# A change to a kernel

A Trainium2 kernel in raw Bass. Each change is traced through the code before it is run; then its result is given, and at the end why.

## The inputs

From the reference program:

~~~python
kernel_name = 'mk_perceiver_d1_seqx_r4_8ad4e3'
~~~

The reference program's inputs, by name, type and shape:

~~~text
x: float32 [16, 64, 512]
ctx_512: float32 [16, 1024, 128]
L0_xattn_Wq: float32 [2048, 512]
L0_xattn_w_kc_q: float32 [16, 128, 384]
L0_xattn_w_kc_kv: float32 [16, 128, 128]
L0_xattn_W_qr: float32 [16, 384, 64]
L0_xattn_W_kr: float32 [16, 128, 64]
L0_xattn_Wo: float32 [512, 2048]
L0_attn_w_qkv: float32 [2560, 512]
L0_attn_w_o: float32 [512, 2048]
L0_ffn_gate_weight: float32 [16, 512]
L0_ffn_expert_bias: float32 [16]
L0_ffn_gate_proj: float32 [16, 256, 512]
L0_ffn_up_proj: float32 [16, 256, 512]
L0_ffn_down_proj: float32 [16, 512, 256]
L0_ffn_shared_gate: float32 [256, 512]
L0_ffn_shared_up: float32 [256, 512]
L0_ffn_shared_down: float32 [512, 256]
~~~

## The kernel

This version passes the check below. Parts that the changes do not touch are left out, as marked.

~~~python
from contextlib import ExitStack
import numpy as np
import concourse.bass as bass
from concourse import mybir
F32 = mybir.dt.float32
F32R = mybir.dt.float32r
ALU = mybir.AluOpType
ACT = mybir.ActivationFunctionType
AX = mybir.AxisListType
P = 128
B, S, D = 16, 64, 512
T = B * S
NT = T // P
KC = D // P
EPS = 1e-5
BANK = 512
L, DC, H, R, CQ = 1024, 128, 16, 64, 384
# ... lines 18 to 22 left out
W_A = W_KQ + W_QR + W_Q
W_B = W_KR + W_KV + W_O
HQ, HKV, DH = 32, 4, 64
REP = HQ // HKV
# ... lines 27 to 32 left out
WCH = 5
# ... lines 34 to 41 left out
NE, TOPK, NG, TOPG, I = 16, 4, 4, 2, 256
GS = NE // NG
SCALING = 2.5
NIT = I // P
# ... lines 46 to 62 left out
def f32(ap):
    return ap.bitcast(F32)
# ... lines 65 to 68 left out
def rope_kv(pool, keep, b, j):
# ... lines 70 to 76 left out
    for half in range(2):
        dst = kt.rearrange("p (l h a two) -> p l h a two", h=2, a=quarter, two=2)[:, :, half]
        src = kv.rearrange("p (l h a two) -> p l h a two", h=2, a=quarter, two=2)[:, :, 1 - half]
# ... lines 80 to 84 left out
def build_queries(nc, ctx, sem, t, keep):
    x_d, w_pairs, qe_d = t["x"], t["w_pairs"], t["qe"]
    ident, F, h1T, eps_pow = keep["ident"], keep["F"], keep["h1T"], keep["eps_pow"]
    def sb(name, shape, dt=F32):
        return ctx.enter_context(nc.sbuf_tensor(name, shape, dt))
    XP = 4
    T_AT, C_AT = 4, 6
    raw = [sb(f"wraw{j}", [P, W_A + W_B]) for j in range(2)]
# ... lines 93 to 108 left out
    psT = ctx.enter_context(nc.psum_tensor("psT", [P, BANK], F32))
# ... lines 110 to 130 left out
    def _(sp):
        for a in range(XP):
            part = slice(a * NT // XP, (a + 1) * NT // XP)
            sp.dma_start(x_all[:, part, :], x_d[part].rearrange("t p c -> p t c")).then_inc(x_in[a], 16)
        for j in range(2):
            sp.dma_start(raw[j][:], w_pairs[j]).then_inc(w_in[j], 16)
        sp.dma_start(keep["rope_tab"], t["rope_x"]).then_inc(keep["tab_in"], 16)
        sp.dma_start(keep["kv_raw"], t["ctx"][0]).then_inc(keep["kv_in"], 16)
        sp.sem_inc(stage_out, 32)
        def step(p, j, more):
            if more:
                sp.wait_ge(c_mm, p + 1)
                sp.wait_ge(wB_ready, p + 1)
                sp.dma_start(raw[j][:], w_pairs[p + 2]).then_inc(w_in[j], 16)
# ... lines 145 to 159 left out
    def _(pool):
# ... lines 161 to 168 left out
        def split_low(j, q):
            pool.wait_ge(wB_hi, q + 1)
            pool.tensor_tensor(WB[j].lo, raw[j][:, W_A:], f32(WB[j].hi), ALU.subtract).then_inc(wB_ready, 1)
        pool.sem_inc(keep["rope_done"], 1)
# ... lines 173 to 182 left out
    def _(act):
        def split_high(j, n):
            act.wait_ge(w_in[j], 16 * n)
            act.copy(WB[j].hi, raw[j][:, W_A:]).then_inc(wB_hi, 1)
# ... lines 187 to 227 left out
    def _(dve):
        dve.sem_inc(e_free, 2)
        dve.sem_inc(f_free, 2)
# ... lines 231 to 237 left out
        def norm(tt):
            if tt >= 2:
                dve.wait_ge(h1_turned, tt - 1)
            dve.tensor_scalar(h[tt % 2][:], x_all[:, tt, :], mv[:, tt, 0:1], rstd[:, tt:tt + 1],
                              ALU.subtract, ALU.mult).then_inc(h1_made, 1)
        def fold_c(q):
            dve.wait_ge(c_hi, q + 1)
            dve.tensor_tensor(C.lo[:].rearrange("p k m -> p (k m)"), psC[:],
                              f32(C.hi[:].rearrange("p k m -> p (k m)")), ALU.subtract).then_inc(c_ready, 1)
# ... lines 247 to 249 left out
        for tt in range(NT):
            dve.wait_ge(h1_hi, tt + 1)
            dst = slice(tt * P, (tt + 1) * P)
            dve.tensor_tensor(h1T.lo[:, :, dst], (psE if tt % 2 else psQ)[:, 0, :].rearrange("p (k t) -> p k t", k=KC),
                              f32(h1T.hi[:, :, dst]), ALU.subtract).then_inc(h1_lo, 1)
# ... lines 255 to 258 left out
        def step(p, ahead):
            for half in range(2):
                cols = slice(half * BANK, (half + 1) * BANK)
                dve.wait_ge(q_hi, 2 * p + half + 1)
                dve.tensor_tensor(Q.lo[:, cols], psQ[:, half], f32(Q.hi[:, cols]),
                                  ALU.subtract).then_inc(q_ready, 1)
            for jj in range(2):
                for half in range(2):
                    bs = slice(half * B // 2, (half + 1) * B // 2)
                    dve.wait_ge(e_hi, 4 * p + 2 * jj + half + 1)
                    dve.tensor_tensor(stage_w[:, 1, bs, jj, :], psE[:, half].rearrange("p (b s) -> p b s", s=S),
                                      f32(stage_w[:, 0, bs, jj, :]), ALU.subtract).then_inc(e_free, 1)
                if ahead and jj == 0:
                    fold_c(p + 1)
            for jj in range(2):
                dve.wait_ge(f_hi, 2 * p + jj + 1)
                dst = bass.ds(2 * p + jj, 1)
                dve.tensor_tensor(F.lo[:, dst, :], psF[:, jj:jj + 1], f32(F.hi[:, dst, :]),
                                  ALU.subtract).then_inc(f_free, 1)
# ... lines 278 to 283 left out
    def _(pe):
# ... lines 285 to 292 left out
        def fold_c(q, j):
            pe.wait_ge(t_ready, q + 1)
            for c in range(KC):
                for jj in range(2):
                    at = c * P + jj * R
                    last = pe.matmul(psC[:, at:at + R], wq(raw[j], jj, c), TW[:, jj, :], start=True, stop=True,
# ... lines 299 to 313 left out
        def step(p, j, ahead, n):
# ... lines 315 to 320 left out
            if ahead:
                fold_t(1 - j, n)
            pe.wait_ge(wB_ready, p + 1)
            for jj in range(2):
# ... lines 325 to 330 left out
                if ahead and jj == 0:
                    fold_c(p + 1, 1 - j)
            for jj in range(2):
                pe.wait_ge(f_free, 2 * p + jj + 1)
                kv, wo = W_KR + jj * DC, W_KR + W_KV + jj * D
                mm3(pe, psF[:, jj], WB[j].at(ALL, slice(kv, kv + DC)), WB[j].at(ALL, slice(wo, wo + D)),
# ... lines 337 to 351 left out
def turn_order(c, has_k):
    out = []
    for k in range(LT):
        out.append(("P", k))
        if c >= 2 and has_k and k in K_STEPS:
            out.append(("K", K_STEPS.index(k)))
        if k == R_STEP:
            out.append(("R", 0))
    return out
def turn_counts(has_k):
# ... lines 362 to 364 left out
            at[(c, *what)] = (len(at), split)
            split += what[0] != "R"
# ... lines 367 to 372 stand in the diff
    qe_d = t["qe"].rearrange("a b d p x -> b d a (p x)")
    def sb(name, shape, dt=F32):
        return ctx.enter_context(nc.sbuf_tensor(name, shape, dt))
# ... lines 376 to 385 left out
    XT, X1, HN = sb("x_tile", [P, D]), sb("x1_tile", [P, D]), sb("h2_tile", [P, D])
    H2 = sb("h2T_tile", [P, 2, D])
# ... lines 388 to 391 left out
    psS = [ctx.enter_context(nc.psum_tensor(f"psS{j}", [P, L], F32)) for j in range(2)]
    psT = [ctx.enter_context(nc.psum_tensor(f"psTr{j}", [P, BANK], F32)) for j in range(2)]
    psV = ctx.enter_context(nc.psum_tensor("psV", [P, BANK], F32))
    psX = ctx.enter_context(nc.psum_tensor("psX", [P, BANK], F32))
# ... lines 396 to 407 left out
    AT = {True: turn_counts(True), False: turn_counts(False)}
# ... lines 409 to 420 left out
    w_in, w_hi, w_ready = keep["wqkv_in"], keep["wqkv_hi"], keep["wqkv_ready"]
    block = ctx.enter_context(nc.Block())
    @block.sync
    def _(sp):
        for done in keep["cleared"]:
            sp.sem_clear(done)
# ... lines 427 to 431 left out
        def fill(r):
            sp.dma_start(t["xs_r"][r], t["zeros"]).then_inc(keep["fill_in"], 16)
        for j in range(2):
# ... lines 435 to 442 stand in the diff
                if not last:
                    sp.wait_ge(s_mm, RT * (HB * i + 3 + j))
                    load_qe(2 * i + 2 + j, j)
# ... lines 446 to 453 stand in the diff
        sp.wait_ge(turned, place(NT - 2, 2, "K", 1, True)[0])
        sp.wait_ge(kv_lo, B - 1)
# ... lines 456 to 460 left out
        for j in range(2):
            sp.wait_ge(w_ready, j + 1)
            sp.dma_start(keep["early"][j], t["w_qkv"][2 + j]).then_inc(w_in[2 + j], 16)
    @block.gpsimd
    def _(pool):
        pool.sem_inc(ct_lo, 1)
        def kv_low(b, j):
            pool.wait_ge(kv_hi, b + 1)
            pool.tensor_tensor(KV[j].lo.rearrange("p l d -> p (l d)"), kr[j],
                               f32(KV[j].hi.rearrange("p l d -> p (l d)")), ALU.subtract).then_inc(kv_lo, 1)
        def ctx_low(n, c):
            cols = (slice((c // 2) * H // 2, (c // 2 + 1) * H // 2), slice((c % 2) * S, (c % 2 + 1) * S))
            pool.wait_ge(ct_hi, n + 1)
            pool.tensor_tensor(CT.lo[:, cols[0], cols[1]], CX[:].rearrange("p (h s) -> p h s", s=S),
                               f32(CT.hi[:, cols[0], cols[1]]), ALU.subtract).then_inc(ct_lo, 1)
# ... lines 476 to 479 left out
        def iteration(i, first, last):
            for c in range(HB):
                n, j, hf, has_k, more = halves(i, c, last)
                if c == 3 and not first:
                    root(i - 1)
                if not (first and c == 0):
# ... lines 486 to 490 left out
                if c < 2 and not last:
                    if first:
# ... lines 493 to 501 left out
    def _(act):
        act.sem_inc(exp_done, 2)
        act.sem_inc(x1_out, 16)
        act.sem_inc(h2_out, 16)
# ... lines 506 to 532 left out
        def turned_k(slot, j, q, count):
            act.wait_ge(turned, count)
            act.copy(KT[j].hi[:, q * BANK:(q + 1) * BANK], psT[slot][:]).then_inc(turned_hi, 1)
# ... lines 536 to 542 left out
        def iteration(i, first, last):
            for c in range(HB):
                n, j, hf, has_k, more = halves(i, c, last)
                for k in range(LT):
                    g = place(i, c, "P", k, has_k)
                    slot = AT[has_k][(c, "P", k)][0] % 2
                    act.wait_ge(turned, g[0])
                    wait(act, pv_done, LT * n + k - PTN + 1 if k >= PTN else LT * n - LT + (LT - 2, LT - 1, LT - 3)[k] + 1)
                    act.copy(PT[k % PTN].hi[:], psT[slot][:]).then_inc(turned_hi, 1)
# ... lines 552 to 560 left out
                    if k == R_STEP:
                        g = place(i, c, "R", 0, has_k)
                        slot = AT[has_k][(c, "R", 0)][0] % 2
                        act.wait_ge(turned, g[0])
                        act.copy(RB[:], psT[slot][:]).then_inc(rows_made, 1)
# ... lines 566 to 582 left out
    def _(dve):
        dve.sem_inc(turned_free, 2)
        dve.sem_inc(cx_done, 1)
        dve.sem_inc(x1_made, 1)
        dve.sem_inc(h2_lo, 1)
# ... lines 588 to 591 left out
        def lo_part(hi_count, out, slot, hi):
            dve.wait_ge(turned_hi, hi_count)
            dve.tensor_tensor(out, psT[slot][:], f32(hi), ALU.subtract).then_inc(turned_free, 1)
# ... lines 595 to 602 left out
        def aggregate(tt):
            dve.wait_ge(ln2, 3 * tt + 1)
            dve.sem_inc(ln2_seen, 1)
# ... lines 606 to 609 left out
        def norm(tt):
            dve.wait_ge(rstd2, tt + 1)
            dve.tensor_scalar(HN[:], X1[:], mv[:, 0:1], rstd[:], ALU.subtract, ALU.mult).then_inc(h2_made, 1)
        def h2_low(tt):
            dve.wait_ge(h2_hi, tt + 1)
            dve.tensor_tensor(H2[:, 1, :].bitcast(F32R), psX[:], H2[:, 0, :], ALU.subtract).then_inc(h2_lo, 1)
        LN_STEPS = {(2, 4): residual, (2, 5): stats, (2, 6): aggregate, (2, 7): variance, (3, 0): norm}
        def wqkv_low(c):
            dve.wait_ge(w_hi, c + 1)
            dve.tensor_tensor(W[c].lo, keep["early"][c], f32(W[c].hi), ALU.subtract).then_inc(w_ready, 1)
# ... lines 620 to 654 left out
        for part in LN_STEPS.values():
# ... lines 656 to 658 left out
    def _(pe):
# ... lines 660 to 709 left out
        def iteration(i, first, last):
            for c in range(HB):
                n, j, hf, has_k, more = halves(i, c, last)
                for k in range(LT):
# ... lines 714 to 716 left out
                    if k % 2 == 0 and more:
                        if k == 0 and c == 0:
                            pe.wait_ge(turned_free, FIRST + 2 if first else place(i - 1, 3, "K", 1, True)[2])
# ... lines 720 to 724 left out
                    if c >= 2 and has_k and k in K_STEPS:
                        q = K_STEPS.index(k)
# ... lines 727 to 732 left out
                    heads = HEADS_AT[c].get(k, ()) if c == 3 or not first else ()
# ... lines 734 to 742 left out
                    if not first and (c, k) == TURN_H2_AT:
# ... lines 744 to 746 left out
        tiles(pe, iteration)
        project(NT - 1, range(H // 4, H))
        turn_h2(NT - 1)
# ... lines 750 to 756 stand in the diff
        return ctx.enter_context(nc.sbuf_tensor(name, shape, dt))
    ws = keep["ws"]
    W = [Shared(ws, c * WSZ, (KC, BANK)) for c in range(WCH)]
# ... lines 760 to 766 stand in the diff
    mask_f, mask = sb("mask_f", [P, BANK]), ws[:, AT_CONST:AT_CONST + BANK]
    ident_r = ws[:, AT_CONST + BANK:AT_CONST + BANK + P]
    HT = [shaped(ws[:, AT_KV + j * HTZ:AT_KV + (j + 1) * HTZ], (2, KC, P)) for j in range(2)]
    QR = sb("q_terms", [P, 2, BANK])
    KR = sb("k_terms", [P, 2, HKV * DH])
    QN, KN = sb("q_rope", [P, BANK]), sb("k_rope", [P, HKV * DH])
    QB = [sb(f"qT{j}", [P, REP, 2, S]) for j in range(2)]
    KB = [sb(f"kTs{j}", [P, HKV, S]) for j in range(2)]
    VB = [Shared(ws, AT_VB + j * VBZ, (2, HKV, 2, DH)) for j in range(2)]
# ... lines 776 to 781 left out
    psS = [ctx.enter_context(nc.psum_tensor(f"psSs{j}", [P, REP, S], F32)) for j in range(2)]
    psP = ctx.enter_context(nc.psum_tensor("psP", [P, REP // 2, P], F32))
    psQ = ctx.enter_context(nc.psum_tensor("psQs", [P, BANK], F32))
    psK = ctx.enter_context(nc.psum_tensor("psK", [P, BANK], F32))
    psT, psTk = (ctx.enter_context(nc.psum_tensor(n, [P, BANK], F32)) for n in ("psTq", "psTk"))
    psO = ctx.enter_context(nc.psum_tensor("psO", [P, BANK], F32))
    w_in = keep["wqkv_in"]
    tab_in = sem("tabs_in")
    ht_in, w_hi, w_ready = keep["ht_in"], keep["wqkv_hi"], keep["wqkv_ready"]
# ... lines 791 to 799 left out
    ao_out = keep["ao_out"]
    def order_k(tt):
        return (HKV + 1) * tt
    def order_q(tt, g):
        return (HKV + 1) * tt + g + 1
    def halves(ap):
        return ap.rearrange("p (h two x) -> p h two x", two=2, x=DH // 2)
    def plan(i, v, last):
# ... lines 808 to 813 stand in the diff
        with eng.Fori(1, NT // 2 - 1) as i:
            for v in range(GI):
                step(i, v, False)
        for v in range(GI):
            step(NT // 2 - 1, v, True)
    block = ctx.enter_context(nc.Block())
    @block.sync
    def _(sp):
# ... lines 822 to 833 stand in the diff
                    sp.wait_ge(ao_out[j], 16 * HKV)
                for j in range(2):
                    sp.dma_start(keep["early"][j].rearrange("p k c -> p (k c)"),
                                 t["ao"][j].rearrange("p h x -> p (h x)")).then_inc(keep["a_in"][j], 16)
            if g == 1 and ahead(GI):
                sp.wait_ge(q_mm, u + 3)
                if isinstance(u, int) and u == 1:
                    sp.wait_ge(keep["h2_out"], 16 * NT + 16)
                sp.dma_start(f32(HT[v // HKV]).rearrange("p a k x -> p a (k x)"),
# ... lines 843 to 851 stand in the diff
                         AO[j][:].rearrange("p (a x) -> p a x", x=P)).then_inc(ao_out[j], 16)
        turns(sp, step)
        store(NGRP - 1, NT - 1, HKV - 1, 1)
    @block.gpsimd
    def _(pool):
# ... lines 857 to 878 left out
        def step(i, v, last):
            u, tt, g, ahead = plan(i, v, last)
            if ahead(3):
# ... lines 882 to 895 stand in the diff
            pool.wait_ge(wo_in[c], 16)
            pool.tensor_copy(WO[c].hi, wo_raw[c]).then_inc(wo_hi, 1)
        turns(pool, step)
    @block.scalar
    def _(act):
        def high(c):
            act.wait_ge(w_in[c], 16)
            act.copy(W[c].hi, raw[c]).then_inc(w_hi, 1)
        def turned(order, dst, n):
            act.wait_ge(t_mm, order + 1)
            src = (psT if n == REP else psTk)[:, 0:n * DH].rearrange("p (h b s) -> p h b s", b=2, s=S)
            for a in range(2):
                for b in range(2):
                    rows = slice(b * DH, (b + 1) * DH)
                    to = dst[rows, a:n:2, b, :] if n == REP else dst[rows, a:n:2, :]
                    act.copy(to, src[a * DH:(a + 1) * DH, :, b, :]).then_inc(t_out, 1)
# ... lines 912 to 916 left out
        def v_high(tt, dst):
            act.wait_ge(k_terms, 3 * tt + 3)
            wait(act, pv_mm, HKV * (tt - 1))
            for b in range(2):
                v = psK[b * S:(b + 1) * S, HKV * DH:].rearrange("p (g x) -> p g x", x=DH)
                for a in range(2):
                    act.copy(dst.hi[a * S:(a + 1) * S, b, :, a, :], v).then_inc(v_hi, 1)
        def attn_out(u, i, v):
            act.wait_ge(pv_mm, u + 1)
            wait(act, ao_out[v % 2], 16 * (GI // 2 * i + v // 2))
# ... lines 927 to 933 left out
        turned(order_k(0), KB[0], HKV)
# ... lines 935 to 939 left out
        def step(i, v, last):
            u, tt, g, ahead = plan(i, v, last)
            if g == 1 and ahead(3):
                v_high(tt + 1, VB[1 - v // HKV])
            if ahead(2):
                if g == 2:
                    turned(order_k(tt + 1), KB[1 - v // HKV], HKV)
                turned(order_q(tt + (g + 2) // HKV, (g + 2) % HKV), QB[v % 2], REP)
# ... lines 948 to 950 left out
            if ahead(1):
                exps(u + 1, (v + 1) % 2)
            if isinstance(u, int) and u == 1:
                act.wait_ge(keep["h2_out"], 16 * NT + 16)
            if not (isinstance(u, int) and u == 0):
# ... lines 956 to 959 left out
    def _(dve):
        def terms(src, dst, rows, scaled, made):
            x, cs, sn = halves(src), halves(dst[:, 0]), halves(dst[:, 1])
# ... lines 963 to 973 left out
        def terms_q(u, src=psQ[:]):
# ... lines 975 to 977 left out
        def low(c):
            dve.wait_ge(w_hi, c + 1)
            dve.tensor_tensor(W[c].lo, raw[c], f32(W[c].hi), ALU.subtract).then_inc(w_ready, 1)
# ... lines 981 to 986 left out
        def v_low(tt, dst):
            dve.wait_ge(v_hi, 4 * tt + 4)
            for b in range(2):
                v = psK[b * S:(b + 1) * S, HKV * DH:].rearrange("p (g x) -> p g x", x=DH)
                for a in range(2):
                    rows = slice(a * S, (a + 1) * S)
                    dve.tensor_tensor(dst.lo[rows, b, :, a, :], v, f32(dst.hi[rows, b, :, a, :]),
                                      ALU.subtract).then_inc(v_lo, 1)
# ... lines 995 to 1006 left out
        def step(i, v, last):
            u, tt, g, ahead = plan(i, v, last)
# ... lines 1009 to 1015 left out
            dve.tensor_tensor(PT[v % 2].lo[:], psP[:], f32(PT[v % 2].hi[:]), ALU.subtract).then_inc(p_lo, 1)
            if last and v - 2 in WO_SPLIT:
                c = WO_SPLIT.index(v - 2)
                dve.wait_ge(wo_hi, c + 1)
                dve.tensor_tensor(WO[c].lo, wo_raw[c], f32(WO[c].hi), ALU.subtract).then_inc(wo_lo, 1)
# ... lines 1021 to 1024 left out
            if last and v == GI - 1:
                dve.wait_ge(wo_hi, HQ // 2 // KC + 1)
                dve.tensor_tensor(AS.lo, a_first, f32(AS.hi), ALU.subtract).then_inc(wo_lo, 1)
        turns(dve, step)
    @block.tensor
    def _(pe):
        def product(tt, j, n, c, out, made):
            pe.wait_ge(w_ready, c + 1)
# ... lines 1033 to 1044 left out
        def turn(dst, src, n, made, count, before):
            pe.wait_ge(made, count)
            wait(pe, t_out, before)
            for q in range(n // 2):
                last = pe.transpose(dst[:, q * P:(q + 1) * P], src[:, q * P:(q + 1) * P], ident[:])
            last.then_inc(t_mm, 1)
        def turn_k(tt):
            turn(psTk, KN, HKV, k_roped, tt + 1, 4 * order_k(tt - 1) + 4)
# ... lines 1053 to 1070 left out
        def values(u, tt, g, j, v_of):
# ... lines 1072 to 1074 left out
            for b in range(2):
                tokens = slice(b * S, (b + 1) * S)
                v = tuple(part[:, b, g].rearrange("p a d -> p (a d)") for part in (v_of.hi, v_of.lo))
# ... lines 1078 to 1090 left out
        def step(i, v, last):
            u, tt, g, ahead = plan(i, v, last)
            g1, kt1 = (g + 1) % HKV, (v + 1) // HKV % 2
            t3, g3 = tt + (g + 3) // HKV, (g + 3) % HKV
            j3, n3 = (v + 3) // HKV % 2, i + 1 + (v + 3) // GI
            if ahead(3):
# ... lines 1097 to 1099 left out
                pe.wait_ge(w_ready, g3 + 2)
                pe.wait_ge(ht_in[j3], 16 * n3)
            for k in range(KC):
                if ahead(3):
# ... lines 1104 to 1107 left out
                if ahead(1) and k == 0:
                    scores_mask(u + 1, tt + (g + 1) // HKV, g1, (v + 1) % 2)
                if ahead(1):
                    scores(g1, (v + 1) % 2, kt1, range(2 * k, 2 * k + 2))
            if ahead(2):
                if g == 2:
                    turn_k(tt + 1)
                turn_q(u + 2, tt + (g + 2) // HKV, (g + 2) % HKV)
            turn_probs(u, v % 2)
            if not (isinstance(u, int) and u == 0):
                values(u - 1, tt if g else tt - 1, (g - 1) % HKV, (v - 1) % 2, VB[(v - 1) // HKV % 2])
        turns(pe, step)
        values(NGRP - 1, NT - 1, HKV - 1, 1, VB[1])
SLOT = 2 * (2 * KC * I + NIT * D)
NSLOT = 5
# ... lines 1123 to 1132 stand in the diff
C_CNT = C_E + NE
C_STEP = C_CNT + NT
C_REAL = C_STEP + NE
C_END = C_REAL + NE
def _route_rows(bias):
    tri = (np.arange(NE)[None, :] < np.arange(NE)[:, None]).astype(np.float32)
    tri_g = (np.arange(NG)[None, :] < np.arange(NG)[:, None]).astype(np.float32)
    slot = np.arange(NE) % NSLOT
    step = np.where(np.arange(NE) == NE - 1, 0, np.where(slot == NSLOT - 1, 1 - NSLOT, 1)) * SLOT
# ... lines 1142 to 1145 left out
def build_moe(nc, ctx, sem, t, keep):
    ident, eps_pow = keep["ident"], keep["eps_pow"]
    a_in, fill_in = keep["a_in"], keep["fill_in"]
    nh = HQ // 2
    hh = nh // 2
    gu = 2 * KC * I
    wcol = gu + NIT * D
    def sb(name, shape, dt=F32):
        return ctx.enter_context(nc.sbuf_tensor(name, shape, dt))
    early, ahead = keep["early_all"], keep["ahead_all"]
    acc = sb("acc", [P, NT, D])
# ... lines 1157 to 1162 left out
    HN = sb("h3_rows", [P, HR, D])
# ... lines 1164 to 1198 left out
    pb = [ctx.enter_context(nc.psum_tensor(f"bank{j}", [P, BANK], F32)) for j in range(8)]
# ... lines 1200 to 1202 left out
    WO = [Shared(WS, c * WSZ, (KC, D)) for c in range(nh // KC)]
    a1 = 2 * nh * D
# ... lines 1205 to 1208 left out
    raw = [ahead[:, j * wcol:(j + 1) * wcol] for j in range(2)]
    shared = 3 * SLOT
    hd0 = 2 * SLOT
    Hd = [WS[:, hd0 + j * NIT * T:hd0 + (j + 1) * NIT * T].rearrange("p (i x) -> p i x", x=T) for j in range(2)]
# ... lines 1213 to 1215 left out
    XT = [tuple(part[:, j * KC:(j + 1) * KC, :] for part in (AS0.hi, AS0.lo)) for j in range(2)]
    ht = h3[1][:, KC - 1, :].rearrange("p (j a i x) -> p j a i x", j=2, a=2, i=NIT)
# ... lines 1218 to 1220 left out
    G = [ahead[:, j * BANK:(j + 1) * BANK] for j in range(2 * wcol // BANK)]
# ... lines 1222 to 1224 left out
    con_in, gate_in, raw_in = sem("con_in"), sem("gate_in3"), [sem(f"raw_in{j}") for j in range(2)]
    pool_in = [sem(f"pool_in{j}") for j in range(2)]
    a_hi, a_lo, proj_half = sem("a_hi"), sem("a_lo"), sem("proj_half")
    x2_made, ln3, ln3_seen, rstd3, h3_made = sem("x2_made"), sem("ln3"), sem("ln3_seen"), sem("rstd3"), sem("h3_made")
    h3_turned, h3_hi, h3_lo = sem("h3_turned"), sem("h3_hi"), sem("h3_lo")
    gate_hi, gate_lo, logit_mm, sig_made = sem("gate_hi"), sem("gate_lo"), sem("logit_mm"), sem("sig_made")
    route, sel_made, prefix_mm, pos_made = sem("route"), sem("sel_made"), sem("prefix_mm"), sem("pos_made")
# ... lines 1232 to 1238 stand in the diff
    x_in = [sem(f"xs_in{j}") for j in range(XR)]
    x_turned, xt_hi, xt_lo = sem("x_turned"), sem("xt_hi"), sem("xt_lo")
    g_mm, g_silu, g_prod = sem("g_mm"), sem("g_silu"), sem("g_prod")
# ... lines 1242 to 1245 left out
    M = 2 * NIT
    def turned_cols(tt):
        return slice(tt * P, (tt + 1) * P)
    block = ctx.enter_context(nc.Block())
    @block.sync
    def _(sp):
# ... lines 1252 to 1258 left out
        sp.dma_start(raw[0], t["w_exp"][0]).then_inc(raw_in[0], 16)
        sp.dma_start(raw[1], t["w_exp"][1]).then_inc(raw_in[1], 16)
        sp.dma_start(acc[:, NT // 2:, :], t["x1"][NT // 2:].rearrange("t p c -> p t c")).then_inc(x1_in[1], 16)
        for tt in range(2, NT):
            sp.wait_ge(a_lo, 2 * tt - 2)
            if tt == NT - 1:
                for j in range(2):
                    sp.wait_ge(keep["ao_out"][j], 16 * NGRP // 2)
            sp.dma_start(A[tt % 2], t["ao"][tt]).then_inc(a_in[tt % 2], 16)
            if tt == 4:
                sp.wait_ge(sh_lo, 1)
                sp.dma_start(raw[0], t["w_exp"][2]).then_inc(raw_in[0], 16)
# ... lines 1271 to 1273 left out
        def block_at(i):
            return sp.value_load(tab[0:1, 2 * NTILE + i:2 * NTILE + i + 1], min_val=0, max_val=NBLK - 1)
        def landed(i):
            sp.wait_ge(y_out[i % YR], 16 * (i // YR + 1))
            sp.sem_inc(y_landed, 1)
# ... lines 1279 to 1298 left out
    def _(pool):
        def ao_low(q):
            tt, hf = q // 2, q % 2
            pool.wait_ge(a_hi, q + 1)
            pool.tensor_tensor(AS[q][1], A[tt % 2][:, hf * hh:(hf + 1) * hh, :], f32(AS[q][0]),
                               ALU.subtract).then_inc(a_lo, 1)
# ... lines 1305 to 1309 left out
                pool.wait_ge(pos_made, tt + 1)
            pool.indirect_dma_start(rows, bass.IndirectOffsetOnAxis(ap=pos_i[:, tt, k:k + 1], axis=0),
                                    HN[:, tt % HR, :], None).then_inc(scattered[tt % HR], 16)
# ... lines 1313 to 1323 stand in the diff
        pool.wait_ge(fill_in, 16 * NBLK // NT)
        for tt in range(NT):
            root(tt)
# ... lines 1327 to 1335 left out
                scatter(tt - 2, 3)
        for tt in range(NT - 2, NT):
            for k in range(TOPK):
# ... lines 1339 to 1352 stand in the diff
                pool.wait_ge(d_mm, NT)
            else:
# ... lines 1355 to 1365 stand in the diff
            k, tt = g // NT, g % NT
            if tt == 0:
                e = NE - TOPK + k
                pool.wait_ge(y_landed, pool.value_load(cum_i[0:1, e:e + 1], min_val=1, max_val=NTILE + 1))
                pool.sem_inc(gather_free, 1)
# ... lines 1371 to 1377 left out
    def _(act):
# ... lines 1379 to 1389 left out
        act.sem_inc(a_hi, 1)
# ... lines 1391 to 1393 left out
        for tt in range(NT):
# ... lines 1395 to 1402 left out
            if tt == 1:
                act.wait_ge(raw_in[0], 16)
                act.wait_ge(proj_half, 1)
                act.copy(WS[:, shared:shared + wcol], raw[0]).then_inc(sh_hi, 1)
        h3_high(NT - 1)
        act.wait_ge(proj_half, 2 * NT)
        act.wait_ge(raw_in[1], 16)
        act.copy(WS[:, 0:wcol], raw[1]).then_inc(e0_hi, 1)
        sigmoid(NT - 1)
        for m in range(M):
            cols = slice(m // NIT * BANK, (m // NIT + 1) * BANK)
# ... lines 1414 to 1417 left out
            act.copy(Hd[0][:, m % NIT, cols], HF[m % 2]).then_inc(hid_hi, 1)
# ... lines 1419 to 1422 left out
        def silu(i):
            act.wait_ge(g_mm, i + 1)
            wait(act, g_prod, i - 1)
            act.activation(SG[i % 2][:, 0:I], psG[i % 2][:, 0:I], ACT.Silu).then_inc(g_silu, 1)
        def ht_high(i):
            act.wait_ge(h_turned, i + 1)
            wait(act, tile_done, i)
            act.copy(HT[i % 2][0], psHT[i % 2][:, 0:I].rearrange("p (k x) -> p k x", k=NIT)).then_inc(ht_hi, 1)
# ... lines 1431 to 1445 left out
    def _(dve):
# ... lines 1447 to 1454 left out
        def x2_stats(tt):
# ... lines 1456 to 1460 left out
            dve.sem_inc(ln3_seen, 1)
            dve.bn_stats(st[j][:], x2).then_inc(ln3, 1)
            dve.wait_ge(ln3, 3 * tt + 1)
            dve.sem_inc(ln3_seen, 1)
# ... lines 1465 to 1474 left out
        def h3_low(tt):
            dst = turned_cols(tt)
            dve.wait_ge(h3_hi, tt + 1)
            dve.tensor_tensor(h3[1][:, :, dst], psH[tt % 2][:].rearrange("p (k x) -> p k x", k=KC),
                              f32(h3[0][:, :, dst]), ALU.subtract).then_inc(h3_lo, 1)
# ... lines 1480 to 1522 left out
        def table_cols():
# ... lines 1524 to 1539 left out
            dve.sem_inc(cols_made, 1)
# ... lines 1541 to 1544 left out
        def sort_slots(step):
            big = [P, NT, TOPK, TOPK]
            src, dst = ((pos_all, pos_s), (cw, cw_s))[step > 5]
# ... lines 1548 to 1565 left out
        def hidden_low(m):
            cols = slice(m // NIT * BANK, (m // NIT + 1) * BANK)
            dve.wait_ge(hid_hi, m + 1)
            dve.tensor_tensor(Hd[1][:, m % NIT, cols], HF[m % 2], f32(Hd[0][:, m % NIT, cols]),
                              ALU.subtract).then_inc(hid_lo, 1)
        dve.sem_inc(tile_done, 1)
        dve.sem_inc(y_landed, 1)
        dve.wait_ge(gate_hi, 1)
        dve.tensor_tensor(gate.lo[:], gate_f[:], f32(gate.hi[:]), ALU.subtract).then_inc(gate_lo, 1)
        for j in range(2):
            dve.wait_ge(keep["ao_out"][j], 16 * NGRP // 2)
        free(dve.memset(seen[0][:], 0.0))
        dve.wait_ge(con_in, 64)
        for tt in range(NT):
# ... lines 1580 to 1590 left out
            if tt == 1:
                dve.wait_ge(sh_hi, 1)
                dve.tensor_tensor(WS[:, shared + wcol:shared + 2 * wcol], raw[0], f32(WS[:, shared:shared + wcol]),
                                  ALU.subtract).then_inc(sh_lo, 1)
        last = NT - 1
# ... lines 1596 to 1608 left out
        dve.tensor_tensor(WS[:, wcol:2 * wcol], raw[1], f32(WS[:, 0:wcol]), ALU.subtract).then_inc(e0_lo, 1)
# ... lines 1610 to 1617 left out
        def xt_low(i):
            dve.wait_ge(xt_hi, i + 1)
            dve.tensor_tensor(XT[i % 2][1], psXT[i % 2][:].rearrange("p (k x) -> p k x", k=KC), f32(XT[i % 2][0]),
                              ALU.subtract).then_inc(xt_lo, 1)
        def gated(i):
            dve.wait_ge(g_silu, i + 1)
            wait(dve, h_turned, i - 1)
            dve.tensor_tensor(HF[i % 2][:, 0:I], psG[i % 2][:, I:2 * I], SG[i % 2][:, 0:I], ALU.mult).then_inc(g_prod, 1)
        def ht_low(i):
            dve.wait_ge(ht_hi, i + 1)
            dve.tensor_tensor(HT[i % 2][1], psHT[i % 2][:, 0:I].rearrange("p (k x) -> p k x", k=NIT),
                              f32(HT[i % 2][0]), ALU.subtract).then_inc(ht_lo, 1)
# ... lines 1630 to 1651 left out
    def _(pe):
# ... lines 1653 to 1735 left out
        for tt in range(NT):
            if tt % (NT // 2) == 0:
                pe.wait_ge(hid_lo, (tt // (NT // 2) + 1) * NIT)
            wait(pe, acc_made, tt - 1)
            for k in range(NIT):
                cols = turned_cols(tt)
                last = mm3(pe, psD[tt % 2][:], (Hd[0][:, k, cols], Hd[1][:, k, cols]), shared_w(gu + k * D, D),
                           k == 0, k == NIT - 1)
# ... lines 1744 to 1746 left out
        def gate_up(i, off, ks):
# ... lines 1748 to 1752 left out
            for k in ks:
                w = tuple(WS[:, bass.ds(off + (part * wcol + k * 2 * I), 2 * I)] for part in range(2))
# ... lines 1755 to 1757 left out
        def turn_h(i):
            pe.wait_ge(g_prod, i + 1)
            wait(pe, ht_lo, i - 1)
            for k in range(NIT):
                last = pe.transpose(psHT[i % 2][:, k * P:(k + 1) * P], HF[i % 2][:, k * P:(k + 1) * P], ident[:])
            last.then_inc(h_turned, 1)
        def down(i, off):
# ... lines 1765 to 1768 left out
            for k in range(NIT):
                w = tuple(WS[:, bass.ds(off + (part * wcol + gu + k * D), D)] for part in range(2))
                last = mm3(pe, psD[i % 2][:], (HT[i % 2][0][:, k, :], HT[i % 2][1][:, k, :]), w, k == 0, k == NIT - 1)
            last.then_inc(tile_done, 1)
        before = None
        for i in range(NTILE):
            ready = pe.value_load(tab[0:1, i:i + 1], min_val=1, max_val=NE)
            off = pe.value_load(tab[0:1, NTILE + i:NTILE + i + 1], min_val=0, max_val=(NSLOT - 1) * SLOT)
            pe.wait_ge(w_ready, ready)
# ... lines 1778 to 1788 left out
def build(nc, t):
    outer = ExitStack()
    with outer:
        def sem(name):
            return outer.enter_context(nc.semaphore(name))
        first = ExitStack()
        def sem_first(name):
            keep["cleared"].append(first.enter_context(nc.semaphore(name)))
            return keep["cleared"][-1]
        ident = outer.enter_context(nc.sbuf_tensor("ident", [P, P], F32))
        eps_pow = outer.enter_context(nc.sbuf_tensor("eps_pow", [P, 1], F32))
        keep = {"ident": ident, "eps_pow": eps_pow, "cleared": []}
        early = outer.enter_context(nc.sbuf_tensor("early", [P, 4, LT * DC], F32))
        keep["ws"] = outer.enter_context(nc.sbuf_tensor("w_slots", [P, WS_ALL], F32R))
        keep["early_all"] = early[:].rearrange("p a x -> p (a x)")
        keep["early"] = [early[:, 2 * j:2 * j + 2].rearrange("p a (k c) -> p (a k) c", c=BANK) for j in range(2)]
        keep["kv_raw"], keep["kv_term"] = early[:, 0], early[:, 3]
        keep["rope_tab"] = early[:, 1].rearrange("p (a x) -> p a x", a=2)
# ... lines 1807 to 1813 stand in the diff
            second = attn.enter_context(nc.sbuf_tensor("kv_rope_second", [P, LT * DC], F32))
            keep["kv_rope"] = [early[:, 2], second[:]]
# ... lines 1816 to 1823 stand in the diff
        keep["ahead"] = [ahead[:, c] for c in range(W_AHEAD)]
# ... lines 1825 to 1830 stand in the diff
    kq = w_kc_q.reshape(NP, 2, P, QT, P).transpose(0, 4, 1, 3, 2).reshape(NP, P, W_KQ)
    qr = W_qr.reshape(NP, 2, QT, P, R).transpose(0, 3, 1, 2, 4).reshape(NP, P, W_QR)
    wq = Wq.reshape(NP, 2, P, D).transpose(0, 2, 1, 3).reshape(NP, P, W_Q)
    kr = W_kr.transpose(0, 2, 1).reshape(NP, P, P)
    kv = w_kc_kv.reshape(NP, 2, P, DC).transpose(0, 2, 1, 3).reshape(NP, P, W_KV)
    wo = Wo.T.reshape(NP, 2, P, D).transpose(0, 2, 1, 3).reshape(NP, P, W_O)
# ... lines 1837 to 1852 left out
def kernel(x, ctx_512, L0_xattn_Wq, L0_xattn_w_kc_q, L0_xattn_w_kc_kv, L0_xattn_W_qr, L0_xattn_W_kr,
# ... lines 1854 to 1865 left out
    gu = np.stack([gates, ups], 1).reshape(NE + 1, 2, I, KC, P).transpose(0, 4, 3, 1, 2)
    dn = downs.reshape(NE + 1, D, NIT, P).transpose(0, 3, 2, 1)
    arrays = {
        "x": A(x).reshape(NT, P, D),
# ... lines 1870 to 1882 left out
        "zeros": np.zeros((NT, P, D), np.float32),
        "w_exp": np.concatenate([gu.reshape(NE + 1, P, 2 * KC * I), dn.reshape(NE + 1, P, NIT * D)], 2),
# ... lines 1885 to 1887 left out
    t = {n: nc.dram_tensor(n, a.shape, F32, kind="ExternalInput").ap() for n, a in arrays.items()}
    t["out"] = nc.dram_tensor("out", (NT, P, D), F32, kind="ExternalOutput").ap()
    t["qe"] = nc.dram_tensor("qe", (2, B, P, NP, 2 * S), F32).ap()
    t["x1"] = nc.dram_tensor("x1", (NT, P, D), F32).ap()
# ... lines 1892 to 1897 stand in the diff
    return r.results[0]["out"].reshape(B, S, D)
~~~

## The check

Each version is built for the chip and then run in the instruction-level simulator with its race detector on. The run must end, and the outputs must be finite and agree with the reference within bounds. A version can fail by a data race, a semaphore race, a deadlock, NaN or inf, wrong values, a read of memory that it has not written, or a refusal by the build. The simulator fills memory that was never written with NaN and refuses most reads of bytes that still belong to an earlier tile.

## Change 1, to the kernel above

~~~diff
--- before.py
+++ after.py
@@ -367,6 +367,7 @@
     return at
 TURNS, SPLITS = len(turn_counts(True)), sum(w[1] != "R" for w in turn_counts(True))
 FIRST = 4
+FILLS = 3
 def build_cross(nc, ctx, sem, t, keep):
     ident, F, eps_pow = keep["ident"], keep["F"], keep["eps_pow"]
     kv_d, x_d, x1_d, h2_d = t["ctx"], t["x"], t["x1"], t["h2T"]
@@ -435,8 +436,9 @@
             load_qe(j, j)
         sp.dma_start(XT[:], x_d[0]).then_inc(xt_in, 16)
         def iteration(i, first, last):
+            if not (first or last):
+                fill(FILLS * i - FILLS)
             if not last:
-                fill(2 * i)
                 for j in range(2):
                     load_kv(2 * i + 2 + j)
             for j in range(2):
@@ -446,8 +448,8 @@
                 if j == 0 and not first:
                     sp.wait_ge(x1_made, i + 1)
                     sp.dma_start(XT[:], x_d[i]).then_inc(xt_in, 16)
-            if not last:
-                fill(2 * i + 1)
+                if not (first or last):
+                    fill(FILLS * i - FILLS + 1 + j)
         tiles(sp, iteration)
         sp.wait_ge(rope_done, B + 1)
         sp.dma_start(keep["early"][0], t["w_qkv"][0]).then_inc(keep["wqkv_in"][0], 16)
@@ -750,7 +752,9 @@
 NGRP = NT * HKV
 GI = 2 * HKV
 WO_SPLIT = (2, 3, 4, 5)
-WO_STEPS = (2, 4, 6, 7)
+WO_STEPS = (0, 1, 2, 3)
+PIECES, PIECE = 3, KC * BANK // 2
+PRE_FIRST, PRE_STEP, NPRE = 7, 2, NT - 3
 def build_self(nc, ctx, sem, t, keep):
     ident, wo_in = keep["ident"], keep["wo_in"]
     def sb(name, shape, dt=F32):
@@ -760,7 +764,11 @@
     a_first = keep["early_all"][:, 0:HQ // 4 * P].rearrange("p (h x) -> p h x", x=P)
     raw = keep["early"] + keep["early"] + keep["ahead"][:1]
     tab = sb("rope_s_tab", [P, 2, 3, DH // 2])
-    wo_raw = keep["ahead"] + [sb("wo_last", [P, KC, BANK])[:]]
+    wo_raw = [sb("wo_first", [P, KC, BANK])[:]] + keep["ahead"]
+    sets = [a.rearrange("p k x -> p (k x)") for a in keep["ahead"]]
+    p_raw, p_high = ([a[:, j * PIECE:(j + 1) * PIECE] for a in sets] for j in range(2))
+    p_in, p_out = keep["pre_in"], keep["pre_out"]
+    pre_seen, pre_hi, pre_lo = sem("pre_seen"), sem("pre_hi"), sem("pre_lo")
     WO = [Shared(ws, c * WSZ, (KC, D)) for c in range(HQ // 2 // KC)]
     AS = Shared(ws, AT_A, (HQ // 4, P))
     wo_hi, wo_lo = sem("wo_hi"), sem("wo_lo")
@@ -808,6 +816,14 @@
         def ahead(k):
             return not last or v + k < GI
         return GI * i + v, 2 * i + v // HKV, v % HKV, ahead
+    def group(i, v):
+        return 2 * i - 1 + v // HKV
+    def has_group(i, v, last):
+        return not last and not (isinstance(i, int) and v < HKV)
+    def has_before(i, v):
+        return not (isinstance(i, int) and i == 0) and not (i_last(i) and v >= HKV)
+    def i_last(i):
+        return isinstance(i, int) and i == NT // 2 - 1
     def turns(eng, step):
         for v in range(GI):
             step(0, v, False)
@@ -822,12 +838,15 @@
         sp.dma_start(tab[:], t["rope_s"]).then_inc(tab_in, 16)
         sp.dma_start(mask_f[:], t["mask"]).then_inc(tab_in, 16)
         sp.dma_start(raw[4], t["w_qkv"][4]).then_inc(w_in[4], 16)
+        for done in keep["cleared_later"]:
+            sp.sem_clear(done)
         def step(i, v, last):
             u, tt, g, ahead = plan(i, v, last)
-            if isinstance(u, int) and u in WO_STEPS:
-                c = WO_STEPS.index(u)
-                if c == 0:
-                    sp.wait_ge(w_ready, WCH)
+            pre_moves(i, v, last)
+            if last and v in WO_STEPS:
+                c = WO_STEPS.index(v)
+                if c:
+                    sp.wait_ge(p_out[c - 1], 32 * NPRE)
                 sp.dma_start(wo_raw[c], t["w_o"][:, c * KC:(c + 1) * KC, :]).then_inc(wo_in[c], 16)
             if last and v == 2:
                 for j in range(2):
@@ -843,9 +862,22 @@
                              t["h2T"][tt + 2]).then_inc(ht_in[v // HKV], 16)
             if not (isinstance(u, int) and u == 0):
                 store(u - 1, tt if g else tt - 1, (g - 1) % HKV, (v - 1) % 2)
-            if g == 2 and not last and not isinstance(i, int):
-                r = 2 * NT - 4 + 2 * i + v // HKV
-                sp.dma_start(t["xs_r"][r], t["zeros"]).then_inc(keep["fill_in"], 16)
+        def pre_moves(i, v, last):
+            g = v % HKV
+            if g < PIECES and has_before(i, v):
+                m = group(i, v) - 1
+                sp.wait_ge(pre_lo, PIECES * m + g + 1)
+                for part, src in enumerate((p_high[g], p_raw[g])):
+                    sp.dma_start(t["w_pre"][m, part, g], src).then_inc(p_out[g], 16)
+            if g >= 1 and has_group(i, v, last):
+                m = group(i, v)
+                if isinstance(i, int):
+                    if v == HKV + 1:
+                        sp.wait_ge(w_ready, WCH)
+                else:
+                    sp.wait_ge(p_out[g - 1], 32 * m)
+                sp.dma_start(p_raw[g - 1], t["w_exp"][PRE_STEP * m + PRE_FIRST + 1, :, (g - 1) * PIECE:g * PIECE]).then_inc(
+                    p_in[g - 1], 16)
         def store(u, tt, g, j):
             sp.wait_ge(ao_made, u + 1)
             sp.dma_start(t["ao"][tt, :, g * KC:(g + 1) * KC, :],
@@ -882,14 +914,29 @@
                 if g == 1:
                     rope_k(tt + 1)
                 rope_q(u + 3, tt + (g + 3) // HKV, (g + 3) % HKV)
+            if g == 3 and has_group(i, v, last):
+                pre_low(group(i, v), 0)
+            if g < 2 and has_before(i, v):
+                pre_low(group(i, v) - 1, g + 1)
             if ahead(1):
                 norm(u + 1, (v + 1) % 2)
+            if g >= 2 and has_group(i, v, last):
+                pre_high(group(i, v), g - 2)
+            if g == 0 and has_before(i, v):
+                pre_high(group(i, v) - 1, 2)
             if last and v in WO_SPLIT:
                 wo_high(WO_SPLIT.index(v))
             if last and v == GI - 2:
                 pool.wait_ge(q_mm, NGRP)
                 pool.wait_ge(keep["a_in"][0], 16)
                 pool.tensor_copy(AS.hi, a_first).then_inc(wo_hi, 1)
+        def pre_high(m, j):
+            pool.wait_ge(p_in[j], 16 * m + 16)
+            pool.sem_inc(pre_seen, 1)
+            pool.tensor_copy(p_high[j].bitcast(F32R), p_raw[j]).then_inc(pre_hi, 1)
+        def pre_low(m, j):
+            pool.wait_ge(pre_hi, PIECES * m + j + 1)
+            pool.tensor_tensor(p_raw[j].bitcast(F32R), p_raw[j], p_high[j], ALU.subtract).then_inc(pre_lo, 1)
         def wo_high(c):
             pool.wait_ge(kv_mm, NT)
             pool.wait_ge(q_mm, NGRP - HKV + c)
@@ -1123,10 +1170,13 @@
 NTILE = NT * TOPK + NE - 1
 DUMMY = 2 * NT
 NBLK = NE * NT + DUMMY
-assert NBLK // NT == 2 * NT - 2 + 2 * (NT // 2 - 2)
+assert NBLK // NT == FILLS * (NT - 2)
 XR, YR, HR = 4, 3, 3
 SORT_AT = 8
 ON_WAY = 3
+WHOLE = tuple(PRE_FIRST + PRE_STEP * m for m in range(NPRE))
+SPLIT = tuple(e for e in range(1, NE) if e not in WHOLE)
+assert WHOLE[-1] == NE - 1 and PIECES * PIECE == 2 * KC * I + NIT * D
 C_BIAS, C_TRI, C_TRIG, C_DIAG = 0, NE, NE + NE * NE, NE + NE * NE + NG * NG
 C_K = C_DIAG + GS * GS
 C_E = C_K + TOPK
@@ -1232,7 +1282,7 @@
     scattered, slot_free = [sem(f"scattered{j}") for j in range(HR)], sem("slot_free")
     cols_made, row_mm, table_made = sem("cols_made"), sem("row_mm"), sem("table_made")
     sh_hi, sh_lo, e0_hi, e0_lo = sem("sh_hi"), sem("sh_lo"), sem("e0_hi"), sem("e0_lo")
-    pool_hi, w_ready = sem("pool_hi"), sem("w_ready")
+    pool_hi, w_ready, whole_in = sem("pool_hi"), sem("w_ready"), sem("whole_in")
     a_mm, silu_made, prod_made, hid_hi, hid_lo = (
         sem(n) for n in ("a_mm", "silu_made", "prod_made", "hid_hi", "hid_lo"))
     d_mm, acc_made = sem("d_mm"), sem("acc_made")
@@ -1313,11 +1363,19 @@
         def slot(e):
             at = e % NSLOT * SLOT
             return WS[:, at:at + wcol], WS[:, at + wcol:at + 2 * wcol]
-        def expert_low(e):
-            pool.tensor_tensor(slot(e)[1], raw[(e + 1) % 2], f32(slot(e)[0]), ALU.subtract).then_inc(w_ready, 1)
-        def expert_load(e):
-            pool.wait_ge(w_ready, e - 1)
-            pool.dma_start(raw[(e + 1) % 2], t["w_exp"][e + 1]).then_inc(pool_in[e % 2], 16)
+        def expert_low(e, j):
+            pool.tensor_tensor(slot(e)[1], raw[j % 2], f32(slot(e)[0]), ALU.subtract).then_inc(w_ready, 1)
+        def expert_load(j):
+            pool.wait_ge(w_ready, SPLIT[j - 2] + 1 if j >= 2 else 1)
+            pool.dma_start(raw[j % 2], t["w_exp"][SPLIT[j] + 1]).then_inc(pool_in[j % 2], 16)
+        def whole_load(e):
+            for part in range(2):
+                pool.dma_start(f32(slot(e)[part]).rearrange("p (s c) -> p s c", s=PIECES),
+                               t["w_pre"][WHOLE.index(e), part].rearrange("s p c -> p s c")).then_inc(whole_in, 16)
+        def whole_ready(e):
+            pool.wait_ge(w_ready, e)
+            pool.wait_ge(whole_in, 32 * (WHOLE.index(e) + 1))
+            pool.sem_inc(w_ready, 1)
         pool.sem_inc(a_lo, 1)
         ao_low(1)
         ao_low(2)
@@ -1339,14 +1397,19 @@
                 scatter(tt, k)
         pool.wait_ge(e0_lo, 1)
         pool.sem_inc(w_ready, 1)
-        expert_load(2)
+        expert_load(1)
         for e in range(1, NE):
             if e == NSLOT:
                 pool.wait_ge(table_made, 2)
-            if e == 1:
-                pool.wait_ge(raw_in[0], 32)
-            else:
-                pool.wait_ge(pool_in[e % 2], 16 * (e // 2))
+            if e in SPLIT:
+                j = SPLIT.index(e)
+                if j == 0:
+                    pool.wait_ge(raw_in[0], 32)
+                else:
+                    pool.wait_ge(pool_in[j % 2], 16 * ((j + 1) // 2))
+            if e == WHOLE[0]:
+                for j in range(PIECES):
+                    pool.wait_ge(keep["pre_out"][j], 32 * NPRE)
             if e == 1:
                 pool.wait_ge(proj_half, 2 * NT)
             elif e < NSLOT:
@@ -1355,11 +1418,17 @@
                 pool.wait_ge(tile_done, pool.value_load(cum_i[0:1, e - NSLOT:e - NSLOT + 1], min_val=1,
                                                         max_val=NTILE + 1))
             pool.sem_inc(slot_free, 1)
-            pool.tensor_copy(slot(e)[0], raw[(e + 1) % 2]).then_inc(pool_hi, 1)
-            pool.wait_ge(pool_hi, e)
-            expert_low(e)
-            if e + 2 < NE:
-                expert_load(e + 2)
+            if e in WHOLE:
+                whole_load(e)
+                continue
+            pool.tensor_copy(slot(e)[0], raw[j % 2]).then_inc(pool_hi, 1)
+            if e - 1 in WHOLE:
+                whole_ready(e - 1)
+            pool.wait_ge(pool_hi, j + 1)
+            expert_low(e, j)
+            if j + 2 < len(SPLIT):
+                expert_load(j + 2)
+        whole_ready(NE - 1)
         pool.wait_ge(w_ready, NE)
         pool.wait_ge(sorted_made, 1)
         for g in range(NT * TOPK):
@@ -1807,7 +1876,7 @@
         for name in ("tab_in", "kv_in", "rope_part", "rope_done", "fill_in", "x1_out", "h2_out", "wqkv_hi", "wqkv_ready"):
             keep[name] = sem(name)
         for name, n in (("ht_in", 2), ("wqkv_in", HQ // REP + 1), ("wo_in", W_AHEAD + 1), ("a_in", 2),
-                        ("ao_out", 2)):
+                        ("ao_out", 2), ("pre_in", 3), ("pre_out", 3)):
             keep[name] = [sem(f"{name}{j}") for j in range(n)]
         with ExitStack() as attn:
             keep["F"] = Shared(keep["ws"], AT_F, (H, D))
@@ -1816,8 +1885,13 @@
             with ExitStack() as ctx:
                 keep["h1T"] = Shared(keep["ws"], AT_QE, (KC, T))
                 build_queries(nc, ctx, sem_first, t, keep)
+            keep["cleared_later"] = []
+            second_sems = ExitStack()
+            def sem_second(name):
+                keep["cleared_later"].append(second_sems.enter_context(nc.semaphore(name)))
+                return keep["cleared_later"][-1]
             with ExitStack() as ctx:
-                build_cross(nc, ctx, sem, t, keep)
+                build_cross(nc, ctx, sem_second, t, keep)
         first.close()
         ahead = outer.enter_context(nc.sbuf_tensor("w_ahead", [P, W_AHEAD, KC, BANK], F32))
         keep["ahead_all"] = ahead[:].rearrange("p c k x -> p (c k x)")
@@ -1825,6 +1899,7 @@
         keep["gate_f"] = outer.enter_context(nc.sbuf_tensor("gate_f", [P, KC, NE], F32))
         with ExitStack() as ctx:
             build_self(nc, ctx, sem, t, keep)
+        second_sems.close()
         with ExitStack() as ctx:
             build_moe(nc, ctx, sem, t, keep)
 def _pack_pairs(w_kc_q, W_qr, Wq, W_kr, w_kc_kv, Wo):
@@ -1892,6 +1967,7 @@
     t["h2T"] = nc.dram_tensor("h2T", (NT, P, 2, D), F32).ap()
     t["ao"] = nc.dram_tensor("ao", (NT, P, HQ // 2, P), F32).ap()
     t["xs"] = nc.dram_tensor("xs", (NBLK, P, D), F32).ap()
+    t["w_pre"] = nc.dram_tensor("w_pre", (NPRE, 2, PIECES, P, PIECE), F32).ap()
     t["xs_r"] = t["xs"].rearrange("(r b) p c -> r b p c", b=NT)
     build(nc, t)
     r = run(nc, [arrays], core_ids=[0])
~~~

### Trace

1. The hunks, in order.
- `FILLS = 3`. The cross sync stream now issues the zero fills of `xs_r` three per middle iteration.
- Self constants: `WO_STEPS = (0,1,2,3)`, `PIECES=3`, `PIECE=1024`, `PRE_FIRST=7`, `PRE_STEP=2`, `NPRE=5`.
- `wo_raw` becomes `wo_first` plus the three `ahead` sets. Each set is halved into `p_raw[j]` and `p_high[j]`, with new `pre_seen`, `pre_hi`, `pre_lo`.
- Helpers `group`, `has_group`, `has_before`, `i_last`.
- Self sync: clears `cleared_later`, adds `pre_moves`, gates Wo loads on `p_out`, and drops the old fills.
- Self pool: `pre_high`, `pre_low`.
- MoE: `WHOLE`, `SPLIT`, `whole_in`, and a reworked expert loop.
- `build`: `pre_in`, `pre_out`, and cross semaphores through `sem_second`, closed after self. DRAM `w_pre` is added.

2. Are all 144 blocks of `xs` zeroed exactly once? `fill(FILLS*i - FILLS)` and `+1+j` for i=1..6 give rows 0,1,2 up to 15,16,17. NBLK = 128+16 = 144, so 18 rows. The assert reads 18 == 3*6. `fill_in` reaches 288, and `pool.wait_ge(fill_in, 16 * NBLK // NT)` asks 2304//8 = 288. The total equals the wait, so no partial count can pass it.

3. Group numbering over self: `turns` runs i=0 as an int, a loop for 1 and 2, then i=3. `has_group` is true at i=0, v>=4 (m=0), i=1 (m=1,2) and i=2 (m=3,4). That makes five groups, equal to `NPRE`. `has_before` stores m=0,1 at i=1, m=2,3 at i=2, and m=4 at i=3, v<4. At i=3, v>=4 `i_last` stops it. Every loaded group is stored once.

4. Buffer reuse inside a set. Loads: piece g-1 at g=1,2,3. Pool: `pre_high` 0 at g=2, 1 at g=3, 2 at the next g=0. `pre_low` 0 at g=3, 1 at g=0, 2 at g=1. Stores: pieces 0,1,2 at the next g=0,1,2.
For m=1 the load of piece 0 at i=1, v=1 waits `p_out[0] >= 32`. Exactly two stores of m=0 were issued at v=0, so 32 means both have landed. The DMA rule that only the full count proves landing is met, because no further store on that semaphore can be in flight. `pre_high(1,0)` then waits `p_in[0] >= 32`, which sits behind that wait, so overwriting `p_high[0]` is ordered too. In the last group, m=4, `p_in` must be 80, and five loads give 80.

5. Does the in-place `pre_low` read finished data? It waits `pre_hi >= 3m+j+1`. Copies run 0,1,2 per group on the same pool queue, so the count names the right copy. The raw half was waited for in `pre_high`. Stores wait `pre_lo >= 3m+g+1`: m=0, g=0 gives 1, and m=4, g=2 gives 15, the last one produced. Closed by those counts.

6. First use of set 0: `raw[4]` is `ahead[0]`, holding w_qkv chunk 4. At i=0, v=5 the sync engine waits `w_ready >= WCH` (5), reached only after `low(4)` has read it. `p_high[0]` is written only after `p_in[0]`, behind the same wait. Sets 1 and 2 have no earlier printed user in self.

7. Could sync and pool wait on each other? Pool at step u, g=2 needs the load issued at sync step u-1, before that step's `store`. That needs `ao_made >= u-1` from sync step u-2, i.e. the output of group u-3+1 = u-2. Its norm was made at pool step u-3. Sync's `q_mm` wait at g=1 comes after that step's load and asks for products made three steps ahead. In the other direction, sync at g=0,1,2 waits for a `pre_lo` of pool's previous step, which needs PE step u-1. ACT's `ao_out` wait reaches back to stores two groups earlier. No cycle forms on the printed lines.

8. Wo at i=3. c=0 loads `wo_first` at v=0, a buffer of its own. c=1,2,3 load `ahead[c-1]` at v=1,2,3 after `p_out[c-1] >= 160`. Piece c-1 of m=4 is stored at v=c-1, one sync step earlier, so the wait can be met. Pool's `wo_high(c)` comes at v=c+2, two steps after its load. `wo_in` has 4 entries. `wo_first` has the same [P, KC, BANK] shape as the buffer it replaces, so space does not grow.

9. MoE indices. WHOLE = 7,9,11,13,15. SPLIT = 1..6,8,10,12,14. The preload reads w_exp row 2m+8 = e+1, the same offset as `SPLIT[j] + 1`. 3*1024 = 3072 = 2048+1024, so the view "p (s c)" fits `wcol`. Part 0 is high and part 1 low, matching the `(p_high[g], p_raw[g])` store order. Both were written through `bitcast(F32R)`, so the bytes are already rounded, and the DMA uses F32 on both sides with no cast.

10. MoE counts by hand.
- e=1: j=0, `raw_in[0] >= 32`, `pool_hi` 1, `w_ready` 2. `expert_load(2)` waits 2.
- e=2: j=1, `pool_in[1] >= 16`, filled by `expert_load(1)` after `e0_lo`.
- e=6: j=5, `pool_in[1] >= 48` from loads 1,3,5. `w_ready` 7.
- e=7: whole; the loop leaves j=2, then `continue`.
- e=8: j=6, `pool_in[0] >= 48` from loads 2,4,6. `whole_ready(7)` waits 7 and 32, making 8. `pool_hi >= 7` is the seventh copy, and low makes 9. `expert_load(8)` waits SPLIT[6]+1 = 9.
- e=14: j=9, `pool_in[1] >= 80` from 1,3,5,7,9. `w_ready` 15.
- End: `whole_ready(15)` waits 15 and 160, then 16.

11. Does `w_ready` show a whole expert too early, or mix its increments? `whole_ready` waits both `w_ready >= e` and all of `whole_in` before its `sem_inc`, and `expert_low` follows on the same queue. At e=8 the slot wait precedes `whole_ready(7)`, but it concerns expert 3's tiles, whose last `down` PE issues behind expert 4's wait, needing `w_ready` 5 only. No loop there.

12. Is the DMA into `slot(e)` ordered after the old slot contents? Readers: the `tile_done` wait. Pool's own earlier writes: at e=7 `w_ready >= 7` was already awaited by `expert_load(7)`, and expert 2 wrote slot 2. At e=12 slot 2 held expert 7's DMA, and `whole_in` was awaited at e=8. At e=15 slot 0 held expert 10, and `w_ready >= 14` has passed by then. An expert with no tiles is therefore covered as well.

13. `w_pre` read after write: `pool.wait_ge(keep["pre_out"][j], 32 * NPRE)` for all three j stands before `whole_load(7)`. Those semaphores belong to `outer`, so no clear touches them. MoE's `raw` spans 6144 columns, all of `ahead`. Self's sync waits drained the stores from those bytes, and the `WO` copies end with that block.

14. Cleared semaphores: cross ones are cleared by sync in self and reused only in MoE, after `second_sems.close()`. Printed self lines use outer or own semaphores. `fill_in`, `x1_out`, `h2_out` and `wqkv_*` stay outer, so the fills still in flight are unaffected. Some cross semaphore lines are left out. Self's peak count grows by nine and cannot be totalled from the print.

15. Weighing. No step leaves a fault. The riskiest new access is the pool DMA from `w_pre` into a live weight slot. It is closed by the `pre_out` wait at 160, the `tile_done` wait and `pool.wait_ge(whole_in, 32 * (WHOLE.index(e) + 1))`. Residual risk lies in the unseen semaphore lines and register pressure in the loop. The forecast is a pass.

Verdict before the run: it passes the check (chance of passing: 86 in 100).

### Result

The version passed the check. It also gave the right result on a Trainium2 chip.

## Why change 1 passed

A near version failed with a semaphore race:

~~~text
SemaphoreRace: Pool (I-9426) increments semaphore 253:w_ready from 13 to 14 and is not ordered after PE (I-16453)'s wait for it >= 13, which can be met by Pool (I-9398) (incremented it to 13) and also by this update: on hardware the wait may pass after either.
~~~

From that version to this one:

~~~diff
--- before.py
+++ after.py
@@ -1374,4 +1374,5 @@
                                t["w_pre"][WHOLE.index(e), part].rearrange("s p c -> p s c")).then_inc(whole_in, 16)
         def whole_ready(e):
+            pool.wait_ge(w_ready, e)
             pool.wait_ge(whole_in, 32 * (WHOLE.index(e) + 1))
             pool.sem_inc(w_ready, 1)
~~~

The weakest place is the handoff on `w_ready` after expert 12. `expert_low(12, 8)` raises it from 12 to 13 when its subtraction completes. `whole_ready(13)` raises it next with a bare `pool.sem_inc(w_ready, 1)`. The Trainium skill's PSUM page says a sequencer-only instruction waits only for earlier work to be dispatched, not completed. The added `pool.wait_ge(w_ready, e)` makes that increment wait for 13, so it can only mean 13 to 14.

The near version lacked the line. Its message names the pair: Pool's 13 to 14 could also meet PE's wait for >= 13, so PE could read expert 12's low part before it is written.

Earlier whole experts were covered by accident. `expert_load(j + 2)` waits `SPLIT[j - 2] + 1` in its own numbering: load 7 waits 7, load 8 waits 9, load 9 waits 11, just before `whole_ready` of 7, 9 and 11. After expert 12, j = 8 and `j + 2 < len(SPLIT)` is 10 < 10, so no load and no wait stands there. `whole_ready(15)` after expert 14 has the same gap, which the message does not name.

The ordering rule comes from the skill page, the two-increment rule from the message.

The trace in hindsight. The forecast was right. Step 11 decided it: `whole_ready` waits `w_ready >= e` before its `sem_inc`. It did not say that the bare increment could otherwise overtake the unfinished subtraction, nor that only experts 13 and 15 depend on the line.

Step 7 is false at "That needs `ao_made >= u-1` from sync step u-2": that step calls `store(u-3)`, which waits for u-2, the output of group u-3, normed at pool step u-4. The no-cycle result stands.

Step 12 is false if "`w_ready >= 14` has passed by then" means a wait: the highest awaited before `whole_load(15)` is 13, and expert 10 needs only 11.

Steps 6, 7 and 14 lean on left-out lines. The pass settles their doubts about deadlock, semaphore clearing and semaphore space.

To carry over. When a bare `sem_inc` shares a counter with increments attached to compute instructions on the same engine, check that each one waits for the previous count, follows an explicit drain of that engine placed after the earlier increments, or is ordered after the waits that the earlier increments serve, and check the last trips, where a conditional load that supplied the wait is skipped.
